# A change to a kernel

A Trainium2 kernel in raw Bass. Each change is traced through the code before it is run; then its result is given, and at the end why.

## The inputs

From the reference program:

~~~python
kernel_name = 'mk_seq_postln_d1_jaxref_r4_5884d6'
~~~

The reference program's inputs, by name, type and shape:

~~~text
L0_attn_x: float32 [4, 2048, 256]
L0_attn_W_in: float32 [256, 1024]
L0_attn_conv_w: float32 [512, 4]
L0_attn_conv_b: float32 [512]
L0_attn_W_x: float32 [512, 48]
L0_attn_W_dt: float32 [16, 512]
L0_attn_b_dt: float32 [512]
L0_attn_A_log: float32 [512, 16]
L0_attn_D: float32 [512]
L0_attn_W_out: float32 [512, 256]
L0_ffn_w_gate: int32 [768, 256]
L0_ffn_w_up: int32 [768, 256]
L0_ffn_w_down: int32 [256, 768]
~~~

## The kernel

This version passes the check below. Parts that the changes do not touch are left out, as marked.

~~~python
from contextlib import ExitStack
import numpy as np
import concourse.bass as bass
from concourse import mybir
F32 = mybir.dt.float32
F32R = mybir.dt.float32r
F16 = mybir.dt.float16
I32 = mybir.dt.int32
ALU = mybir.AluOpType
ACT = mybir.ActivationFunctionType
P = 128
T = 512
TT = T // P
KCONV = 4
HALO = KCONV - 1
LN_EPS = 1e-5
W_SCALE = 1.0 / 127.0
EXP_SET = "natural_log_exp_and_others"
SILU_SET = "silu_and_others"
FILL_AT = {"xin0": (-1, -1), "xin1": (0, 0), "xin2": (2, 3), "yt0": (4,), "yt1": (5,), "yt2": (5,), "conv0": (7,),
           "xin3": (8, 9), "yt3": (8,), "conv1": (11,), "o0": (13, 13, 14, 14), "o1": (14, 14, 14, 14),
           "o2": (16, 16, 16, 16), "o3": (16, 16, 17, 17), "conv2": (17,), "res0": (19, 19), "conv3": (21,),
# ... lines 23 to 28 left out
FILLS = list(FILL_AT)
FRONT = ("xin", "conv", "res", "dtb", "ct", "dt")
F_FILLS = [name for name in FILLS if name.rstrip("0123456789") in FRONT]
K_FILLS = [name for name in FILLS if name not in F_FILLS]
NF, NK = len(F_FILLS), len(K_FILLS)
F_AT = {name: n for n, name in enumerate(F_FILLS)}
K_AT = {name: n for n, name in enumerate(K_FILLS)}
FILL_BANKS, HT_BANKS = 3, 3
TURN_AT = (0, 0, 1, 2)
READ_AT = {"xin0": 2, "xin1": 4, "xin2": 6, "yt0": 7, "yt1": 7, "yt2": 7, "conv0": 10, "xin3": 13, "yt3": 9,
           "conv1": 16, "o0": 16, "o1": 17, "o2": 17, "o3": 18, "conv2": 22, "res0": 21, "conv3": 24, "res1": 27,
           "res2": 27, "x1t0": 32, "x1t1": 32, "res3": 32, "gate0": 33, "gate1": 34, "gate2": 36, "gate3": 37,
           "gate4": 37, "gate5": 38, "up0": 42, "dtb": 41, "up1": 42, "up2": 44, "dt0": 45, "dt1": 47, "ct": 48,
           "up3": 46, "up4": 48, "up5": 48, "dt2": 50, "down0": 54, "down1": 55, "dt3": 61, "down2": 62,
           "down3": 62}
BEAT = {"gate y": [10, 13, 13, 13], "times u": [49, 52, 55, 63], "first sum": [7, 8, 9, 10], "x1 low": [31, 31],
        "mean": [18, 62], "rstd": [20, 64], "shift": [20, 64], "norm": [23, 68], "silu u": 26, "silu gate": 39,
        "silu z": 54}
FIRST_FILLS = ["xin0", "xin1", "xin2", "xin3", "conv0", "res0", "conv1", "res1", "conv2", "res2", "conv3", "res3",
               "dtb", "dt0", "dt1", "dt2", "dt3", "ct"]
FIRST_AT = {name: n for n, name in enumerate(FIRST_FILLS)}
FIRST_BANKS = FILL_BANKS + HT_BANKS
assert sorted(FIRST_FILLS) == sorted(F_FILLS)
assert len(FIRST_FILLS) % FIRST_BANKS == 0
STORE_AT = max(BEAT["norm"][1] + 1 - 64, 0)
AHEAD = 4
SILUS = sorted(BEAT[name] for name in ("silu u", "silu z", "silu gate"))
assert all(b - a > AHEAD + 1 for a, b in zip(SILUS, SILUS[1:]))
def due(names, beat):
    return [name for name in names if READ_AT[name] == beat]
def tiles_due(kind, beat):
    return [n for n, at in enumerate(BEAT[kind]) if at == beat]
def mamba_swiglu(nc, x, x_t, w_in, conv_w, conv_b, w_x, w_dt, b_dt, a_log, d_skip, w_out, w_gate_t, w_up_t,
                 w_down_t, out):
    rows, DM = x.shape
    DI = w_out.shape[0]
    NS = a_log.shape[1]
    R = w_dt.shape[0]
    HID = w_down_t.shape[0]
    SEQ = 2048
    NCH = rows // T
    PER_SEQ = SEQ // T
    KK, DB, HB = DM // P, DI // P, HID // P
    NH = NS * DB
    NSUM = (NS - 1) * TT
    NHT = NS * TT
    PIECE = 2
    NB = NS // PIECE
# ... lines 77 to 79 left out
    XB, XC = 32, 64
    XD = XC + NS
    GROUP = P // KCONV
    GROUPS = P // GROUP
    DBU = 4
# ... lines 85 to 87 left out
    b_rows = nc.dram_tensor("b_rows", [NS, T], F32, kind="Internal").ap()
    with ExitStack() as ctx:
        def sb(name, shape, dt=F32):
            return ctx.enter_context(nc.sbuf_tensor(name, shape, dt))
        def bank(name):
            return ctx.enter_context(nc.psum_tensor(name, [P, T], F32))
        def sem(name):
            return ctx.enter_context(nc.semaphore(name))
# ... lines 96 to 117 left out
        du = sb("du", [P, 2, DB, T])
        xd = sb("xd", [XD, T])
        ct = sb("ct", [P, 2, TT, NS])
        brep = sb("brep", [P, 2, PIECE, T])
        dbu = sb("dbu", [P, DBU, T])
        da_ahead = sb("da_ahead", [P, AHEAD, T])
        h = sb("h", [P, 2, DB, T])
        carry = sb("carry", [P, 2, NS, DB])
        acc = sb("acc", [P, 2, TT, DI])
        kb = sb("kb", [P, HB, T])
        xr = sb("xr", [P, 2, TT, DM])
        x1t = sb("x1t", [P, 2, KK, T], F32R)
        row_sum, neg_mean, sq = sb("row_sum", [P, 2, TT]), sb("neg_mean", [P, TT]), sb("sq", [P, TT])
        rstd = sb("rstd", [P, TT])
        nmr = sb("nmr", [P, TT])
        da = [bank(f"da{n}") for n in range(2)]
        ht = [bank(f"ht{n}") for n in range(HT_BANKS)]
        fill_banks = [bank(f"fill{n}") for n in range(FILL_BANKS)]
        win_loaded, res_loaded = sem("win_loaded"), sem("res_loaded")
        conv_loaded, w_loaded = sem("conv_loaded"), sem("w_loaded")
        small_loaded = sem("small_loaded")
        ones_set = sem("ones_set")
        ident_zero, ident_ready, tiles_set = sem("ident_zero"), sem("ident_ready"), sem("tiles_set")
        taps_ready, a_exp, a_ready, w_ready = sem("taps_ready"), sem("a_exp"), sem("a_ready"), sem("w_ready")
        da_ready, dbu_ready, h_ready = sem("da_ready"), sem("dbu_ready"), sem("h_ready")
        ht_ready, acc_begun, acc_done = sem("ht_ready"), sem("acc_begun"), sem("acc_done")
        carry_saved, carry_reset = sem("carry_saved"), sem("carry_reset")
        first_loaded = [sem(f"first_loaded{m}") for m in range(DB)]
        eye_ready, xs_loaded = sem("eye_ready"), sem("xs_loaded")
        xt_loaded, fp_ready, xin_ready = sem("xt_loaded"), sem("fp_ready"), sem("xin_ready")
        res_raw, conv_raw, u_ready, z_ready = sem("res_raw"), sem("conv_raw"), sem("u_ready"), sem("z_ready")
        xd_ready, ct_ready, softplus_step = sem("xd_ready"), sem("ct_ready"), sem("softplus_step")
        relu_ready = sem("relu_ready")
        delta_ready, du_ready, b_written = sem("delta_ready"), sem("du_ready"), sem("b_written")
        b_loaded = [sem(f"b_loaded{n}") for n in range(2)]
        xr_loaded = [sem(f"xr_loaded{n}") for n in range(2)]
        kp_ready, skip_done = sem("kp_ready"), sem("skip_done")
        y_ready, res1_done = sem("y_ready"), sem("res1_done")
        high_cut, high_ready, low_ready = sem("high_cut"), sem("high_ready"), sem("low_ready")
        gate_raw, gate_ready, hid_ready = sem("gate_raw"), sem("gate_ready"), sem("hid_ready")
        res2_done, mean_ready, sq_done = sem("res2_done"), sem("mean_ready"), sem("sq_done")
        rstd_step, nmr_ready, x1_ready = sem("rstd_step"), sem("nmr_ready"), sem("x1_ready")
        o_ready, out_stored = sem("o_ready"), sem("out_stored")
        block = ctx.enter_context(nc.Block())
        def integers(n):
            return acc[:, n, :, :].rearrange("p t d -> p (t d)")[:, 0:KK * HID].rearrange("p (k n) -> p k n", k=KK)
        def high16(k):
            return kb[:, HB - KK + k, :].bitcast(F16)[:, 0:T]
        squares = kb[:, HB - 1, :].bitcast(mybir.dt.bfloat16).rearrange("p (t d) -> p t d", t=TT)
        def xt_place(c):
            return kb[:, 0:KK, :] if isinstance(c, int) and c == 1 else xt_s[:, :, :]
        def tap_rows(c, m, rows):
            if isinstance(c, int) and c == 0 and m:
                return (h[rows, 0, :, :], h[rows, 1, :, :], da_ahead[rows, :, :])[m - 1]
            return xs[rows, :, :]
        def after(eng, semaphore, value):
            if not isinstance(value, int) or value > 0:
                eng.wait_ge(semaphore, value)
        def fill_bank(name):
            return fill_banks[FILLS.index(name) % FILL_BANKS]
        def front_bank(c, name):
            if isinstance(c, int) and c == 0:
                return (fill_banks + ht)[FIRST_AT[name] % FIRST_BANKS]
            return fill_bank(name)
        def front_filled(c, name):
            if isinstance(c, int) and c == 0:
                return FIRST_AT[name] + 1
            return c * NF + (F_AT[name] + 1)
        def ahead(beat):
            for start in SILUS:
                if start < beat <= start + AHEAD:
                    return beat - start - 1
            return None
        def times_u(eng, unit, c, par, m):
            if m == 0:
                eng.wait_ge(u_ready, c + 1)
            d = delta[:, par, m, :]
            eng.wait_ge(relu_ready, c * DB + m + 1)
            eng.wait_ge(softplus_step, (c * DB + m + 1) * 3)
            unit.tensor_tensor(d, d, du[:, par, m, :], ALU.add).then_inc(delta_ready, 1)
            eng.wait_ge(delta_ready, c * DB + m + 1)
            unit.tensor_tensor(du[:, par, m, :], d, u[:, par, m, :], ALU.mult).then_inc(du_ready, 1)
        def steps(eng, step):
            step(0, 0, None)
            step(1, 1, None)
            with eng.Fori(0, (NCH - 4) // 2) as j:
                step(2 * j + 2, 0, j)
                step(2 * j + 3, 1, j)
            step(NCH - 2, 0, None)
            step(NCH - 1, 1, None)
        @block.sync
        def _(sp):
            def load_xt(c):
                sp.dma_start(xt_place(c), xt_v[:, :, bass.ds(c * T, T)]).then_inc(xt_loaded, 16)
            def tokens(flat, start):
                return flat[bass.ds(start, T * DM)].rearrange("(t p d) -> p t d", p=P, t=TT)
            def load_x(c, par):
                sp.dma_start(xr[:, par, :, :], tokens(x_flat, c * (T * DM))).then_inc(xr_loaded[par], 16)
            def store(c, par):
                sp.wait_ge(o_ready, TT * (c + 1))
                sp.dma_start(tokens(out_flat, c * (T * DM)), xr[:, par, :, :]).then_inc(out_stored, 16)
            def shift_xin(c, m):
                if m == 0 or isinstance(c, int) and c == 0:
                    sp.wait_ge(xin_ready, c * (DB + 1) + (m + 2))
                else:
                    sp.wait_ge(fp_ready, c * NF + (F_AT[f"conv{m - 1}"] + 1))
                for k in range(KCONV):
                    sp.dma_start(tap_rows(c, m, slice(k * GROUP, (k + 1) * GROUP)), xin[:, m, k:k + T])\
                        .then_inc(first_loaded[m] if isinstance(c, int) and c == 0 else xs_loaded, 16)
            def write_b(c):
                for half in range(2):
                    after(sp, b_loaded[half], 8 * NB * c)
                after(sp, xd_ready, 2 * c + 2)
                sp.dma_start(b_rows, xd[XB:XB + NS, :]).then_inc(b_written, 16)
            def spread_b(c, p, later=0):
                if p == 0:
# ... lines 234 to 248 left out
            sp.dma_start(wx_s[:, :, 0:R], w_x_v[:, :, 0:R]).then_inc(small_loaded, 16)
            sp.dma_start(wx_s[:, :, XB:XB + NS], w_x_v[:, :, R:R + NS]).then_inc(small_loaded, 16)
            sp.dma_start(wx_s[:, :, XC:XC + NS], w_x_v[:, :, R + NS:R + 2 * NS]).then_inc(small_loaded, 16)
            sp.dma_start(wdt_s[0:R, :], w_dt).then_inc(small_loaded, 16)
            sp.dma_start(wdt_s[R:R + 1, :], b_dt.rearrange("(a n) -> a n", a=1)).then_inc(small_loaded, 16)
# ... lines 254 to 266 left out
            SP_ORDER = [kind for _, kind in sorted(
# ... lines 268 to 274 left out
            def step(i, par, j):
                first, last = [isinstance(i, int) and i == c for c in (0, NCH - 1)]
                for kind, n in SP_ORDER:
                    if kind == "b":
                        spread_b(i, n)
                    elif kind == "next b" and not last:
                        spread_b(i, n, 1)
                    elif kind == "xin" and not last:
                        shift_xin(i + 1, n)
                    elif kind == "write b" and not last:
                        write_b(i + 1)
                    elif kind == "store" and not (isinstance(i, int) and i < 2):
                        store(i - 2, par)
                    elif kind == "load x" and not (isinstance(i, int) and i < 2):
                        sp.wait_ge(out_stored, 16 * (i - 1))
                        load_x(i, par)
                    elif kind == "xt" and not (isinstance(i, int) and i + 2 >= NCH):
                        after(sp, fp_ready, (i + 1) * NF + max(F_AT[name] for name in ("xin3", "res3")) + 1)
                        load_xt(i + 2)
            steps(sp, step)
            store(NCH - 2, NCH % 2)
            for t in range(TT):
                sp.wait_ge(o_ready, TT * (NCH - 1) + t + 1)
                sp.dma_start(out[(NCH - 1) * T + t * P:(NCH - 1) * T + (t + 1) * P, :], xr[:, (NCH - 1) % 2, t, :])\
                    .then_inc(out_stored, 16)
            sp.wait_ge(xt_loaded, 16 * NCH)
            sp.wait_ge(out_stored, 16 * (NCH - 1) + 16 * TT)
            sp.wait_ge(b_written, 16 * NCH)
        @block.tensor
        def _(pe):
# ... lines 305 to 343 left out
            def in_proj(c, name, m, k):
                if k == 0:
                    pe.wait_ge(xt_loaded, 16 * (c + 1))
                    wait_bank(c - 1, name)
                mm = nc.tensor.matmul(front_bank(c, name)[:, :], win_s[:, k, m * P:(m + 1) * P], xt_place(c)[:, k, :],
                                      start=(k == 0), stop=(k == KK - 1))
                if k == KK - 1:
                    mm.then_inc(fp_ready, 1)
# ... lines 352 to 371 left out
            def turn_c(c):
                pe.wait_ge(xd_ready, 2 * c + 2)
                wait_bank(c - 1, "ct")
                for t in range(TT):
                    mm = nc.tensor.matmul(front_bank(c, "ct")[:, t * NS:(t + 1) * NS], xd[XC:XC + NS, t * P:(t + 1) * P],
                                          ident[XC:XC + NS, XC:XC + NS], start=True, stop=True)
                mm.then_inc(fp_ready, 1)
            def dt_proj(c, name, m):
                pe.wait_ge(xd_ready, 2 * c + 2)
                wait_bank(c - 1, name)
                nc.tensor.matmul(front_bank(c, name)[:, :], wdt_s[:, m * P:(m + 1) * P], xd[0:R + 1, :],
                                 start=True, stop=True).then_inc(fp_ready, 1)
            def turn_sum(c, name, par, m):
                pe.wait_ge(acc_done, (c + 1) * NSUM)
                wait_bank(c + 1, name)
                for t in range(TT):
                    mm = nc.tensor.transpose(fill_bank(name)[:, t * P:(t + 1) * P],
                                             acc[:, par, t, m * P:(m + 1) * P], ident[:, :])
                mm.then_inc(kp_ready, 1)
# ... lines 391 to 398 left out
            def turn_x1(c, name, par, k):
                pe.wait_ge(x1_ready, (c + 1) * TT)
                wait_bank(c + 1, name)
                for t in range(TT):
                    mm = nc.tensor.transpose(fill_bank(name)[:, t * P:(t + 1) * P],
                                             xr[:, par, t, k * P:(k + 1) * P], ident[:, :])
                mm.then_inc(kp_ready, 1)
# ... lines 406 to 423 left out
            def fill_ahead(i, beat):
                for m in range(DB):
                    for k, at in enumerate(FILL_AT[f"xin{m}"]):
                        if at == beat - NH:
                            in_proj(i + 2, f"xin{m}", m, k)
# ... lines 429 to 460 left out
            def turn(i, q):
                n, t = q // TT, q % TT
                pe.wait_ge(h_ready, i * NH + (n + 1) * DB)
                before = ht_before(q)
                if 0 <= before < TT:
# ... lines 466 to 472 left out
            def ht_before(q):
                return q - HT_BANKS if q >= HT_BANKS else max(p for p in range(NHT) if (p - q) % HT_BANKS == 0) - NHT
            def turns(i, beat):
                n = beat // TT - 1
                for t in range(TT):
                    if TURN_AT[t] == beat % TT:
                        turn(i - 1 if n < 0 else i, (NS - 1 if n < 0 else n) * TT + t)
# ... lines 480 to 490 left out
            pe.wait_ge(small_loaded, 16 * 7)
            pe.wait_ge(tiles_set, 5)
            for m in range(DB):
                dt_b(0, 0, m)
# ... lines 495 to 505 left out
            def step(i, par, j):
                first, last = [isinstance(i, int) and i == c for c in (0, NCH - 1)]
                for beat in range(NH):
                    if not first or beat >= DB:
                        turns(i, beat)
                    fill(i, 1 - par, beat, not last, not first)
                    if not (isinstance(i, int) and i + 2 >= NCH):
                        fill_ahead(i, beat)
# ... lines 514 to 519 left out
        def _(act):
            def copy(dst, src):
                return nc.scalar.activation(dst, src, ACT.Copy)
            def front(c, par, beat, j):
                if beat == 0:
                    start = T + HALO * ((j + 1) % 2) if j is not None and par == 0 else T
                    after(act, xin_ready, c * (DB + 1))
                    copy(xin[:, :, 0:HALO], xin[:, :, bass.ds(start, HALO)]).then_inc(xin_ready, 1)
                read_front(c, par, due(F_FILLS, beat))
            def read_front(c, par, names):
                for name in names:
# ... lines 531 to 536 left out
                    elif name[:3] == "res":
                        after(act, y_ready, (c - 2) * DB + m + 1)
                        copy(z[:, par, m, :], b[:, :]).then_inc(res_raw, 1)
                    elif name[:4] == "conv":
                        after(act, skip_done, (c - 2) * DB + m + 1)
# ... lines 542 to 550 left out
                    else:
                        d = delta[:, par, m, :]
                        done = (c * DB + m) * 3
                        nc.scalar.activation(du[:, par, m, :], b[:, :], ACT.Relu).then_inc(relu_ready, 1)
                        nc.scalar.activation(d, b[:, :], ACT.Abs).then_inc(softplus_step, 1)
                        act.wait_ge(softplus_step, done + 1)
                        nc.scalar.activation(d, d, ACT.Exp, scale=-1.0).then_inc(softplus_step, 1)
                        act.wait_ge(softplus_step, done + 2)
                        nc.scalar.activation(d, d, ACT.Ln, bias=1.0).then_inc(softplus_step, 1)
            def silu_u(c, par):
                nc.scalar.preload_act_table_set(SILU_SET)
                act.wait_ge(conv_raw, (c + 1) * DB)
                nc.scalar.activation(u[:, par, :, :], u[:, par, :, :], ACT.Silu).then_inc(u_ready, 1)
                nc.scalar.preload_act_table_set(EXP_SET)
            def silu_g(c):
                nc.scalar.preload_act_table_set(SILU_SET)
                act.wait_ge(gate_raw, (c + 1) * HB)
                nc.scalar.activation(kb[:, :, :], kb[:, :, :], ACT.Silu).then_inc(gate_ready, 1)
                nc.scalar.preload_act_table_set(EXP_SET)
            def silu_z(c, par):
                nc.scalar.preload_act_table_set(SILU_SET)
                act.wait_ge(res_raw, (c + 1) * DB)
                nc.scalar.activation(z[:, par, :, :], z[:, par, :, :], ACT.Silu).then_inc(z_ready, 1)
                nc.scalar.preload_act_table_set(EXP_SET)
            def reciprocal_std(c, par, which):
                if which:
                    act.wait_ge(x1_ready, TT * (c + 1))
                elif isinstance(c, int):
                    after(act, o_ready, TT * c)
                act.wait_ge(mean_ready, 2 * c + which + 1)
                for t in range(TT):
                    nc.scalar.activation(squares[:, t, :], xr[:, par, t, :], ACT.Square, bias=neg_mean[:, t:t + 1],
                                         accum_out=sq[:, t:t + 1]).then_inc(sq_done, 1)
                act.wait_ge(sq_done, TT * (2 * c + which + 1))
                nc.scalar.activation(rstd[:, :], sq[:, :], ACT.Ln, bias=eps_s[:, 0:1], scale=1.0 / DM)\
                    .then_inc(rstd_step, 1)
                act.wait_ge(rstd_step, 2 * (2 * c + which) + 1)
                nc.scalar.activation(rstd[:, :], rstd[:, :], ACT.Exp, scale=-0.5).then_inc(rstd_step, 1)
            def normalise(c, par, which, done):
                act.wait_ge(nmr_ready, 2 * c + which + 1)
                for t in range(TT):
                    nc.scalar.activation(xr[:, par, t, :], xr[:, par, t, :], ACT.Identity, bias=nmr[:, t:t + 1],
                                         scale=rstd[:, t:t + 1]).then_inc(done, 1)
            def back(c, par, beat):
                alone = isinstance(c, int) and c == NCH - 1
                for name in due(K_FILLS, beat):
                    n = int(name[-1])
                    b = fill_bank(name)
                    if name[:3] == "x1t":
                        act.wait_ge(kp_ready, c * NK + K_AT[name] + 1)
                        copy(high16(n), b[:, :]).then_inc(high_cut, 1)
                        act.wait_ge(high_cut, c * KK + n + 1)
                        copy(x1t[:, 0, n, :], high16(n)).then_inc(high_ready, 1)
                    elif name[:4] == "gate":
                        act.wait_ge(kp_ready, c * NK + K_AT[name] + 1)
                        nc.scalar.activation(kb[:, n, :], b[:, :], ACT.Silu if alone else ACT.Copy, scale=W_SCALE)\
                            .then_inc(gate_raw, 1)
                    elif alone and (name[0] == "o" or name[:4] == "down"):
                        tile_norm(c, par, int(name[0] == "d"), n)
                if not alone:
                    norms(c, par, beat)
            def tile_norm(c, par, which, t):
# ... lines 613 to 615 left out
                else:
                    act.wait_ge(o_ready, TT * c)
                act.wait_ge(mean_ready, 2 * c + k + 1)
                nc.scalar.activation(h[:, which, t, 0:DM], xr[:, par, t, :], ACT.Square, bias=neg_mean[:, t:t + 1],
                                     accum_out=sq[:, t:t + 1]).then_inc(sq_done, 1)
                act.wait_ge(sq_done, TT * 2 * c + k + 1)
                nc.scalar.activation(rstd[:, t:t + 1], sq[:, t:t + 1], ACT.Ln, bias=eps_s[:, 0:1], scale=1.0 / DM)\
                    .then_inc(rstd_step, 1)
                act.wait_ge(rstd_step, 2 * (2 * c + k) + 1)
                nc.scalar.activation(rstd[:, t:t + 1], rstd[:, t:t + 1], ACT.Exp, scale=-0.5).then_inc(rstd_step, 1)
                act.wait_ge(nmr_ready, 2 * c + k + 1)
                nc.scalar.activation(xr[:, par, t, :], xr[:, par, t, :], ACT.Identity, bias=nmr[:, t:t + 1],
                                     scale=rstd[:, t:t + 1]).then_inc((x1_ready, o_ready)[which], 1)
            def norms(c, par, beat):
                for which in tiles_due("rstd", beat):
                    reciprocal_std(c, par, which)
                for which in tiles_due("norm", beat):
                    normalise(c, par, which, (x1_ready, o_ready)[which])
            def exp(i, par, beat):
                n, m = beat // DB, beat % DB
                if n == 0:
                    act.wait_ge(delta_ready, i * DB + m + 1)
                slot = ahead(beat)
                if slot is None:
                    dst, used = da[beat % 2], beat - 2
                    while ahead(used) is not None:
                        used -= 2
                else:
                    dst = da_ahead[:, slot, :]
                    window = SILUS.index(beat - slot - 1)
                    used = (SILUS[window - 1] - (0 if window else NH)) + 1 + slot
                after(act, h_ready, i * NH + used + 1)
                nc.scalar.activation(dst[:, :], delta[:, par, m, :], ACT.Exp, scale=a_s[:, m, n:n + 1])\
                    .then_inc(da_ready, 1)
            def begin_sum(i, par, q):
                act.wait_ge(ct_ready, i + 1)
                act.wait_ge(ht_ready, i * NHT + q + 1)
                nc.scalar.activation(acc[:, par, q, :], ht[q % HT_BANKS][:, :], ACT.Copy, scale=ct[:, par, q, 0:1])\
                    .then_inc(acc_begun, 1)
            nc.scalar.preload_act_table_set(SILU_SET)
            act.wait_ge(conv_loaded, 32)
            act.wait_ge(tiles_set, 5)
            copy(xin[:, :, 0:HALO], xin[:, :, T:T + HALO]).then_inc(xin_ready, 1)
            read_front(0, 0, FIRST_FILLS[:FIRST_AT["conv3"] + 1])
            act.wait_ge(conv_raw, DB)
            nc.scalar.activation(u[:, 0, :, :], u[:, 0, :, :], ACT.Silu).then_inc(u_ready, 1)
            read_front(0, 0, ["res3"])
            act.wait_ge(res_raw, DB)
            nc.scalar.activation(z[:, 0, :, :], z[:, 0, :, :], ACT.Silu).then_inc(z_ready, 1)
            nc.scalar.preload_act_table_set(EXP_SET)
            act.wait_ge(small_loaded, 16 * 7)
# ... lines 667 to 669 left out
            def step(i, par, j):
                first, last = [isinstance(i, int) and i == c for c in (0, NCH - 1)]
                for beat in range(NH):
                    if ahead(beat) is None:
                        exp(i, par, beat)
                    for t in tiles_due("first sum", beat):
                        begin_sum(i, par, t)
                    if not (isinstance(i, int) and i < 2):
                        norms(i - 2, par, NH + beat)
                    if not first:
                        back(i - 1, 1 - par, beat)
                    if not last:
                        front(i + 1, 1 - par, beat, j)
                    if beat in SILUS:
                        for b in range(beat + 1, beat + 1 + AHEAD):
                            exp(i, par, b)
                    if beat == BEAT["silu u"] and not last:
                        silu_u(i + 1, 1 - par)
                    if beat == BEAT["silu z"] and not last:
                        silu_z(i + 1, 1 - par)
                    if beat == BEAT["silu gate"] and not first:
                        silu_g(i - 1)
            steps(act, step)
            for beat in range(NH):
                if beat == READ_AT["gate0"]:
                    nc.scalar.preload_act_table_set(SILU_SET)
                norms(NCH - 2, NCH % 2, NH + beat)
                back(NCH - 1, (NCH - 1) % 2, beat)
                if beat == READ_AT["gate5"]:
                    nc.scalar.preload_act_table_set(EXP_SET)
        @block.gpsimd
        def _(pool):
            nc.gpsimd.memset(ident[:, :], 0.0).then_inc(ident_zero, 1)
            pool.wait_ge(ident_zero, 1)
            nc.gpsimd.affine_select(out=ident[:, :], in_=ident[:, :], compare_op=ALU.not_equal, fill=1.0, base=0,
                                    pattern=[[-1, P]], channel_multiplier=1).then_inc(ident_ready, 1)
            def gate_y(c, par, m):
                if m == 0:
                    pool.wait_ge(z_ready, c + 1)
                pool.wait_ge(skip_done, c * DB + m + 1)
                nc.gpsimd.tensor_tensor(kb[:, m, :], kb[:, m, :], z[:, par, m, :], ALU.mult).then_inc(y_ready, 1)
            def times_b(i, par, beat):
                n, m = beat // DB, beat % DB
                if n == 0:
                    pool.wait_ge(du_ready, i * DB + m + 1)
                if n % PIECE == 0 and m == 0:
                    piece = n // PIECE
                    pool.wait_ge(b_loaded[piece % 2], 8 * NB * i + 16 * (piece // 2 + 1))
                after(pool, h_ready, i * NH + beat + 1 - DBU)
                nc.gpsimd.tensor_tensor(dbu[:, beat % DBU, :], du[:, par, m, :],
                                        brep[:, n // PIECE % 2, n % PIECE, :], ALU.mult).then_inc(dbu_ready, 1)
            def step(i, par, j):
                first, last = [isinstance(i, int) and i == c for c in (0, NCH - 1)]
                for beat in range(NH):
                    times_b(i, par, beat)
                    for m in [] if first else tiles_due("gate y", beat):
                        gate_y(i - 1, 1 - par, m)
                    for m in [] if last else tiles_due("times u", beat):
                        times_u(pool, nc.gpsimd, i + 1, 1 - par, m)
            steps(pool, step)
        @block.vector
        def _(dve):
            def residual(c, par, name, which):
                n, t = K_AT[name], int(name[-1])
                dve.wait_ge(kp_ready, c * NK + n + 1)
                nc.vector.scalar_tensor_tensor(out=xr[:, par, t, :], in0=fill_bank(name)[:, 0:DM], scalar=1.0,
                                               in1=xr[:, par, t, :], op0=ALU.mult, op1=ALU.add,
                                               accum_out=row_sum[:, which, t:t + 1])\
                    .then_inc((res1_done, res2_done)[which], 1)
            def minus_mean(c, which):
                dve.wait_ge((res1_done, res2_done)[which], (c + which + 1) * TT)
                if which:
                    dve.wait_ge(nmr_ready, 2 * c + 1)
                nc.vector.tensor_scalar(neg_mean[:, :], row_sum[:, which, :], -1.0 / DM, None, ALU.mult)\
                    .then_inc(mean_ready, 1)
            def shift(c, which):
                dve.wait_ge(rstd_step, 2 * (2 * c + which + 1))
                nc.vector.scalar_tensor_tensor(out=nmr[:, :], in0=neg_mean[:, :], scalar=1.0, in1=rstd[:, :],
                                               op0=ALU.mult, op1=ALU.mult).then_inc(nmr_ready, 1)
            def back(c, par, beat):
                alone = isinstance(c, int) and c == NCH - 1
                for name in due(K_FILLS, beat):
                    n, m = K_AT[name], int(name[-1])
                    if name[:2] == "yt":
                        dve.wait_ge(kp_ready, c * NK + n + 1)
                        nc.vector.scalar_tensor_tensor(out=kb[:, m, :], in0=u[:, par, m, :], scalar=d_s[:, m:m + 1],
                                                       in1=fill_bank(name)[:, :], op0=ALU.mult, op1=ALU.add)\
                            .then_inc(skip_done, 1)
                        if alone:
                            dve.wait_ge(z_ready, c + 1)
                            dve.wait_ge(skip_done, c * DB + m + 1)
                            nc.vector.tensor_tensor(kb[:, m, :], kb[:, m, :], z[:, par, m, :], ALU.mult)\
                                .then_inc(y_ready, 1)
                    elif name[:2] == "up":
                        if alone:
                            dve.wait_ge(gate_raw, c * HB + m + 1)
                        else:
                            dve.wait_ge(gate_ready, c + 1)
                        dve.wait_ge(kp_ready, c * NK + n + 1)
                        nc.vector.scalar_tensor_tensor(out=kb[:, m, :], in0=fill_bank(name)[:, :], scalar=W_SCALE,
                                                       in1=kb[:, m, :], op0=ALU.mult, op1=ALU.mult)\
                            .then_inc(hid_ready, 1)
                    elif name[0] == "o":
                        if m == 0:
                            dve.wait_ge(xr_loaded[par], 8 * (c - par) + 16)
                        residual(c, par, name, 0)
                        if alone:
                            tile_shift(c, 0, m)
                    elif name[:4] == "down":
                        residual(c, par, name, 1)
                        if alone:
                            tile_shift(c, 1, m)
                for k in tiles_due("x1 low", beat):
                    dve.wait_ge(high_cut, c * KK + k + 1)
                    nc.vector.tensor_tensor(x1t[:, 1, k, :], fill_bank(f"x1t{k}")[:, :], high16(k), ALU.subtract)\
                        .then_inc(low_ready, 1)
                if not alone:
                    norms(c, beat)
            def tile_shift(c, which, t):
                k = which * TT + t
                dve.wait_ge((res1_done, res2_done)[which], (c + which) * TT + t + 1)
                if which:
                    dve.wait_ge(nmr_ready, 2 * c + TT)
                nc.vector.tensor_scalar(neg_mean[:, t:t + 1], row_sum[:, which, t:t + 1], -1.0 / DM, None, ALU.mult)\
                    .then_inc(mean_ready, 1)
                dve.wait_ge(rstd_step, 2 * (2 * c + k + 1))
                nc.vector.scalar_tensor_tensor(out=nmr[:, t:t + 1], in0=neg_mean[:, t:t + 1], scalar=1.0,
                                               in1=rstd[:, t:t + 1], op0=ALU.mult, op1=ALU.mult)\
                    .then_inc(nmr_ready, 1)
            def norms(c, beat):
                for which in tiles_due("mean", beat):
                    minus_mean(c, which)
                for which in tiles_due("shift", beat):
                    shift(c, which)
            def scan(i, beat):
                n, m = beat // DB, beat % DB
                slot = ahead(beat)
                dve.wait_ge(da_ready, i * NH + beat + 1)
                dve.wait_ge(dbu_ready, i * NH + beat + 1)
                after(dve, ht_ready, i * NHT + (n - 1) * TT)
                after(dve, carry_saved, i * NS + n - 1)
                nc.vector.tensor_tensor_scan(h[:, n % 2, m, :], da[beat % 2][:, :] if slot is None
                                             else da_ahead[:, slot, :], dbu[:, beat % DBU, :],
                                             carry[:, 1, n, m:m + 1], ALU.mult, ALU.add).then_inc(h_ready, 1)
            def save_carry(i, n):
                dve.wait_ge(h_ready, i * NH + (n + 1) * DB)
                nc.vector.tensor_copy(carry[:, 1, n, :], h[:, n % 2, :, T - 1]).then_inc(carry_saved, 1)
            def sum_states(i, par, q):
                n, t = q // TT, q % TT
                if n == 0:
                    return
                dve.wait_ge(ht_ready, i * NHT + q + 1)
                if n == 1:
                    dve.wait_ge(acc_begun, i * TT + t + 1)
                else:
                    dve.wait_ge(acc_done, i * NSUM + q - 2 * TT + 1)
                nc.vector.scalar_tensor_tensor(out=acc[:, par, t, :], in0=ht[q % HT_BANKS][:, :],
                                               scalar=ct[:, par, t, n:n + 1], in1=acc[:, par, t, :],
                                               op0=ALU.mult, op1=ALU.add).then_inc(acc_done, 1)
            nc.vector.memset(carry[:, :, :, :], 0.0).then_inc(tiles_set, 1)
            nc.vector.memset(xin[:, :, T:T + 2 * HALO], 0.0).then_inc(tiles_set, 1)
            nc.vector.memset(wx_s[:, :, R:XB], 0.0).then_inc(tiles_set, 1)
            nc.vector.memset(wx_s[:, :, XB + NS:XC], 0.0).then_inc(tiles_set, 1)
            nc.vector.memset(ones_row[:, :], 0.0).then_inc(ones_set, 1)
            dve.wait_ge(ones_set, 1)
            nc.vector.memset(ones_row[0:XB, :], 1.0).then_inc(ones_set, 1)
            dve.wait_ge(ones_set, 2)
            nc.vector.memset(ones_row[0:R, :], 0.0).then_inc(ones_set, 1)
            dve.wait_ge(ones_set, 3)
            nc.vector.memset(eps_s[:, :], LN_EPS).then_inc(tiles_set, 1)
            nc.vector.memset(row_sum[:, :, :], 0.0).then_inc(res2_done, TT)
            dve.wait_ge(res2_done, TT)
            dve.wait_ge(tiles_set, 5)
            dve.wait_ge(ident_ready, 1)
            dve.wait_ge(conv_loaded, 32)
            for k in range(KCONV):
                rows = slice(k * GROUP, (k + 1) * GROUP)
                nc.vector.tensor_copy(eye[rows, :], ident[rows, rows]).then_inc(eye_ready, 1)
            dve.wait_ge(eye_ready, KCONV)
            for m in range(DB):
# ... lines 850 to 853 left out
            for n, w in enumerate((wg_s, wu_s)):
                nc.vector.tensor_copy(w[:, :, :], integers(n).bitcast(I32)).then_inc(w_ready, 1)
            nc.vector.tensor_scalar(wd_s[:, :, :], wd_s[:, :, :].bitcast(I32), W_SCALE, None, ALU.mult)\
                .then_inc(w_ready, 1)
            dve.wait_ge(a_exp, 1)
            nc.vector.tensor_scalar(a_s[:, :, :], a_s[:, :, :], -1.0, None, ALU.mult).then_inc(a_ready, 1)
            for m in range(DB):
                times_u(dve, nc.vector, 0, 0, m)
            def step(i, par, j):
                first = isinstance(i, int) and i == 0
                if not first:
                    save_carry(i - 1, NS - 1)
                if j is not None and par == 0:
                    dve.wait_ge(carry_saved, i * NS)
                    nc.vector.tensor_copy(carry[:, 1, :, :], carry[:, bass.ds((j + 1) % 2, 1), :, :])\
                        .then_inc(carry_reset, 1)
                    dve.wait_ge(carry_reset, j + 1)
                for beat in range(NH):
                    scan(i, beat)
                    if beat >= DB and beat % DB == 1:
                        save_carry(i, beat // DB - 1)
                    if beat > DB:
                        sum_states(i, par, beat - DB - 1)
                    elif not first:
                        sum_states(i - 1, 1 - par, NHT - DB - 1 + beat)
                    if not (isinstance(i, int) and i < 2):
                        norms(i - 2, NH + beat)
                    if not first:
                        back(i - 1, 1 - par, beat)
            steps(dve, step)
            for q in range(NHT - DB - 1, NHT):
                sum_states(NCH - 1, (NCH - 1) % 2, q)
            for beat in range(NH):
                norms(NCH - 2, NH + beat)
                back(NCH - 1, (NCH - 1) % 2, beat)
def groups_apart(w):
    xin, res = w[:, :w.shape[1] // 2], w[:, w.shape[1] // 2:]
    xin = xin.reshape(w.shape[0], -1, KCONV, P // KCONV).swapaxes(2, 3).reshape(xin.shape)
    return np.concatenate([xin, res], axis=1)
def taps_first(w):
    group = P // KCONV
    return w.reshape(-1, group, KCONV).transpose(2, 1, 0).reshape(P, -1)
def kernel(L0_attn_x, L0_attn_W_in, L0_attn_conv_w, L0_attn_conv_b, L0_attn_W_x, L0_attn_W_dt, L0_attn_b_dt,
# ... lines 897 to 902 left out
    rows = x.reshape(-1, x.shape[-1])
# ... lines 904 to 914 left out
    args = [nc.dram_tensor(name, a.shape, mb.dt.from_np(a.dtype), kind="ExternalInput").ap()
            for name, a in arrays.items()]
    out = nc.dram_tensor("out", rows.shape, mb.dt.from_np(rows.dtype), kind="ExternalOutput").ap()
# ... lines 918 to 921 left out
~~~

## The check

Each version is built for the chip and then run in the instruction-level simulator with its race detector on. The run must end, and the outputs must be finite and agree with the reference within bounds. A version can fail by a data race, a semaphore race, a deadlock, NaN or inf, wrong values, a read of memory that it has not written, or a refusal by the build. The simulator fills memory that was never written with NaN and refuses most reads of bytes that still belong to an earlier tile.

## Change 1, to the kernel above

~~~diff
--- before.py
+++ after.py
@@ -42,8 +42,7 @@
            "up3": 46, "up4": 48, "up5": 48, "dt2": 50, "down0": 54, "down1": 55, "dt3": 61, "down2": 62,
            "down3": 62}
 BEAT = {"gate y": [10, 13, 13, 13], "times u": [49, 52, 55, 63], "first sum": [7, 8, 9, 10], "x1 low": [31, 31],
-        "mean": [18, 62], "rstd": [20, 64], "shift": [20, 64], "norm": [23, 68], "silu u": 26, "silu gate": 39,
-        "silu z": 54}
+        "mean": [18, 62], "rstd": [20, 64], "shift": [22, 66], "norm": [24, 68], "silu uz": 33, "silu gate": 39}
 FIRST_FILLS = ["xin0", "xin1", "xin2", "xin3", "conv0", "res0", "conv1", "res1", "conv2", "res2", "conv3", "res3",
                "dtb", "dt0", "dt1", "dt2", "dt3", "ct"]
 FIRST_AT = {name: n for n, name in enumerate(FIRST_FILLS)}
@@ -51,8 +50,9 @@
 assert sorted(FIRST_FILLS) == sorted(F_FILLS)
 assert len(FIRST_FILLS) % FIRST_BANKS == 0
 STORE_AT = max(BEAT["norm"][1] + 1 - 64, 0)
-AHEAD = 4
-SILUS = sorted(BEAT[name] for name in ("silu u", "silu z", "silu gate"))
+AHEAD = 2
+SILUS = sorted(BEAT[name] for name in ("silu uz", "silu gate"))
+SAVE_AT = 3
 assert all(b - a > AHEAD + 1 for a, b in zip(SILUS, SILUS[1:]))
 def due(names, beat):
     return [name for name in names if READ_AT[name] == beat]
@@ -121,8 +121,8 @@
         brep = sb("brep", [P, 2, PIECE, T])
         dbu = sb("dbu", [P, DBU, T])
         da_ahead = sb("da_ahead", [P, AHEAD, T])
-        h = sb("h", [P, 2, DB, T])
-        carry = sb("carry", [P, 2, NS, DB])
+        h = sb("h", [P, 2, DB, T + 1])
+        carry = sb("carry", [P, NS, DB])
         acc = sb("acc", [P, 2, TT, DI])
         kb = sb("kb", [P, HB, T])
         xr = sb("xr", [P, 2, TT, DM])
@@ -141,7 +141,7 @@
         taps_ready, a_exp, a_ready, w_ready = sem("taps_ready"), sem("a_exp"), sem("a_ready"), sem("w_ready")
         da_ready, dbu_ready, h_ready = sem("da_ready"), sem("dbu_ready"), sem("h_ready")
         ht_ready, acc_begun, acc_done = sem("ht_ready"), sem("acc_begun"), sem("acc_done")
-        carry_saved, carry_reset = sem("carry_saved"), sem("carry_reset")
+        carry_saved, zeros_set = sem("carry_saved"), sem("zeros_set")
         first_loaded = [sem(f"first_loaded{m}") for m in range(DB)]
         eye_ready, xs_loaded = sem("eye_ready"), sem("xs_loaded")
         xt_loaded, fp_ready, xin_ready = sem("xt_loaded"), sem("fp_ready"), sem("xin_ready")
@@ -168,7 +168,7 @@
             return kb[:, 0:KK, :] if isinstance(c, int) and c == 1 else xt_s[:, :, :]
         def tap_rows(c, m, rows):
             if isinstance(c, int) and c == 0 and m:
-                return (h[rows, 0, :, :], h[rows, 1, :, :], da_ahead[rows, :, :])[m - 1]
+                return (h[rows, 0, :, 0:T], h[rows, 1, :, 0:T], dbu[rows, :, :])[m - 1]
             return xs[rows, :, :]
         def after(eng, semaphore, value):
             if not isinstance(value, int) or value > 0:
@@ -557,21 +557,26 @@
                         nc.scalar.activation(d, d, ACT.Exp, scale=-1.0).then_inc(softplus_step, 1)
                         act.wait_ge(softplus_step, done + 2)
                         nc.scalar.activation(d, d, ACT.Ln, bias=1.0).then_inc(softplus_step, 1)
-            def silu_u(c, par):
+            def silu_uz(c, par):
                 nc.scalar.preload_act_table_set(SILU_SET)
                 act.wait_ge(conv_raw, (c + 1) * DB)
                 nc.scalar.activation(u[:, par, :, :], u[:, par, :, :], ACT.Silu).then_inc(u_ready, 1)
+                act.wait_ge(res_raw, (c + 1) * DB)
+                nc.scalar.activation(z[:, par, :, :], z[:, par, :, :], ACT.Silu).then_inc(z_ready, 1)
                 nc.scalar.preload_act_table_set(EXP_SET)
             def silu_g(c):
                 nc.scalar.preload_act_table_set(SILU_SET)
                 act.wait_ge(gate_raw, (c + 1) * HB)
                 nc.scalar.activation(kb[:, :, :], kb[:, :, :], ACT.Silu).then_inc(gate_ready, 1)
                 nc.scalar.preload_act_table_set(EXP_SET)
-            def silu_z(c, par):
-                nc.scalar.preload_act_table_set(SILU_SET)
-                act.wait_ge(res_raw, (c + 1) * DB)
-                nc.scalar.activation(z[:, par, :, :], z[:, par, :, :], ACT.Silu).then_inc(z_ready, 1)
-                nc.scalar.preload_act_table_set(EXP_SET)
+            def minus_mean(c, which):
+                act.wait_ge((res1_done, res2_done)[which], (c + which + 1) * TT)
+                if which:
+                    act.wait_ge(nmr_ready, 2 * c + 1)
+                elif isinstance(c, int):
+                    after(act, nmr_ready, 2 * c)
+                nc.scalar.activation(neg_mean[:, :], row_sum[:, which, :], ACT.Copy, scale=-1.0 / DM)\
+                    .then_inc(mean_ready, 1)
             def reciprocal_std(c, par, which):
                 if which:
                     act.wait_ge(x1_ready, TT * (c + 1))
@@ -627,6 +632,8 @@
                 nc.scalar.activation(xr[:, par, t, :], xr[:, par, t, :], ACT.Identity, bias=nmr[:, t:t + 1],
                                      scale=rstd[:, t:t + 1]).then_inc((x1_ready, o_ready)[which], 1)
             def norms(c, par, beat):
+                for which in tiles_due("mean", beat):
+                    minus_mean(c, which)
                 for which in tiles_due("rstd", beat):
                     reciprocal_std(c, par, which)
                 for which in tiles_due("norm", beat):
@@ -683,10 +690,8 @@
                     if beat in SILUS:
                         for b in range(beat + 1, beat + 1 + AHEAD):
                             exp(i, par, b)
-                    if beat == BEAT["silu u"] and not last:
-                        silu_u(i + 1, 1 - par)
-                    if beat == BEAT["silu z"] and not last:
-                        silu_z(i + 1, 1 - par)
+                    if beat == BEAT["silu uz"] and not last:
+                        silu_uz(i + 1, 1 - par)
                     if beat == BEAT["silu gate"] and not first:
                         silu_g(i - 1)
             steps(act, step)
@@ -718,15 +723,42 @@
                 after(pool, h_ready, i * NH + beat + 1 - DBU)
                 nc.gpsimd.tensor_tensor(dbu[:, beat % DBU, :], du[:, par, m, :],
                                         brep[:, n // PIECE % 2, n % PIECE, :], ALU.mult).then_inc(dbu_ready, 1)
+            def shift(c, which):
+                pool.wait_ge(mean_ready, 2 * c + which + 1)
+                pool.wait_ge(rstd_step, 2 * (2 * c + which + 1))
+                nc.gpsimd.tensor_tensor(nmr[:, :], neg_mean[:, :], rstd[:, :], ALU.mult).then_inc(nmr_ready, 1)
+            def save_carry(i, n, ends):
+                start = T - 1 + ends
+                pool.wait_ge(h_ready, i * NH + (n + 1) * DB)
+                nc.gpsimd.tensor_copy(carry[:, n, :], h[:, n % 2, :, bass.ds(start, 1)].rearrange("p m o -> p (m o)"))\
+                    .then_inc(carry_saved, 1)
             def step(i, par, j):
                 first, last = [isinstance(i, int) and i == c for c in (0, NCH - 1)]
+                if j is None:
+                    ends, ended = [int(c % PER_SEQ == PER_SEQ - 1) for c in (i, i - 1)]
+                else:
+                    ends, ended = ((j + 1) % 2, 0) if par else (0, j % 2)
                 for beat in range(NH):
                     times_b(i, par, beat)
+                    n = beat // DB - 1
+                    if beat % DB == SAVE_AT and n >= 0:
+                        save_carry(i, n, ends)
+                    elif beat == SAVE_AT and not first:
+                        save_carry(i - 1, NS - 1, ended)
+                    for which in [] if first else tiles_due("shift", beat):
+                        shift(i - 1, which)
+                    for which in [] if isinstance(i, int) and i < 2 else tiles_due("shift", NH + beat):
+                        shift(i - 2, which)
                     for m in [] if first else tiles_due("gate y", beat):
                         gate_y(i - 1, 1 - par, m)
                     for m in [] if last else tiles_due("times u", beat):
                         times_u(pool, nc.gpsimd, i + 1, 1 - par, m)
+            nc.gpsimd.memset(h[:, :, :, T:T + 1], 0.0).then_inc(zeros_set, 1)
+            pool.wait_ge(zeros_set, 1)
             steps(pool, step)
+            for beat in range(NH):
+                for which in tiles_due("shift", NH + beat):
+                    shift(NCH - 2, which)
         @block.vector
         def _(dve):
             def residual(c, par, name, which):
@@ -736,16 +768,6 @@
                                                in1=xr[:, par, t, :], op0=ALU.mult, op1=ALU.add,
                                                accum_out=row_sum[:, which, t:t + 1])\
                     .then_inc((res1_done, res2_done)[which], 1)
-            def minus_mean(c, which):
-                dve.wait_ge((res1_done, res2_done)[which], (c + which + 1) * TT)
-                if which:
-                    dve.wait_ge(nmr_ready, 2 * c + 1)
-                nc.vector.tensor_scalar(neg_mean[:, :], row_sum[:, which, :], -1.0 / DM, None, ALU.mult)\
-                    .then_inc(mean_ready, 1)
-            def shift(c, which):
-                dve.wait_ge(rstd_step, 2 * (2 * c + which + 1))
-                nc.vector.scalar_tensor_tensor(out=nmr[:, :], in0=neg_mean[:, :], scalar=1.0, in1=rstd[:, :],
-                                               op0=ALU.mult, op1=ALU.mult).then_inc(nmr_ready, 1)
             def back(c, par, beat):
                 alone = isinstance(c, int) and c == NCH - 1
                 for name in due(K_FILLS, beat):
@@ -783,8 +805,6 @@
                     dve.wait_ge(high_cut, c * KK + k + 1)
                     nc.vector.tensor_tensor(x1t[:, 1, k, :], fill_bank(f"x1t{k}")[:, :], high16(k), ALU.subtract)\
                         .then_inc(low_ready, 1)
-                if not alone:
-                    norms(c, beat)
             def tile_shift(c, which, t):
                 k = which * TT + t
                 dve.wait_ge((res1_done, res2_done)[which], (c + which) * TT + t + 1)
@@ -796,11 +816,6 @@
                 nc.vector.scalar_tensor_tensor(out=nmr[:, t:t + 1], in0=neg_mean[:, t:t + 1], scalar=1.0,
                                                in1=rstd[:, t:t + 1], op0=ALU.mult, op1=ALU.mult)\
                     .then_inc(nmr_ready, 1)
-            def norms(c, beat):
-                for which in tiles_due("mean", beat):
-                    minus_mean(c, which)
-                for which in tiles_due("shift", beat):
-                    shift(c, which)
             def scan(i, beat):
                 n, m = beat // DB, beat % DB
                 slot = ahead(beat)
@@ -808,12 +823,9 @@
                 dve.wait_ge(dbu_ready, i * NH + beat + 1)
                 after(dve, ht_ready, i * NHT + (n - 1) * TT)
                 after(dve, carry_saved, i * NS + n - 1)
-                nc.vector.tensor_tensor_scan(h[:, n % 2, m, :], da[beat % 2][:, :] if slot is None
+                nc.vector.tensor_tensor_scan(h[:, n % 2, m, 0:T], da[beat % 2][:, :] if slot is None
                                              else da_ahead[:, slot, :], dbu[:, beat % DBU, :],
-                                             carry[:, 1, n, m:m + 1], ALU.mult, ALU.add).then_inc(h_ready, 1)
-            def save_carry(i, n):
-                dve.wait_ge(h_ready, i * NH + (n + 1) * DB)
-                nc.vector.tensor_copy(carry[:, 1, n, :], h[:, n % 2, :, T - 1]).then_inc(carry_saved, 1)
+                                             carry[:, n, m:m + 1], ALU.mult, ALU.add).then_inc(h_ready, 1)
             def sum_states(i, par, q):
                 n, t = q // TT, q % TT
                 if n == 0:
@@ -826,7 +838,7 @@
                 nc.vector.scalar_tensor_tensor(out=acc[:, par, t, :], in0=ht[q % HT_BANKS][:, :],
                                                scalar=ct[:, par, t, n:n + 1], in1=acc[:, par, t, :],
                                                op0=ALU.mult, op1=ALU.add).then_inc(acc_done, 1)
-            nc.vector.memset(carry[:, :, :, :], 0.0).then_inc(tiles_set, 1)
+            nc.vector.memset(carry[:, :, :], 0.0).then_inc(tiles_set, 1)
             nc.vector.memset(xin[:, :, T:T + 2 * HALO], 0.0).then_inc(tiles_set, 1)
             nc.vector.memset(wx_s[:, :, R:XB], 0.0).then_inc(tiles_set, 1)
             nc.vector.memset(wx_s[:, :, XB + NS:XC], 0.0).then_inc(tiles_set, 1)
@@ -861,30 +873,18 @@
                 times_u(dve, nc.vector, 0, 0, m)
             def step(i, par, j):
                 first = isinstance(i, int) and i == 0
-                if not first:
-                    save_carry(i - 1, NS - 1)
-                if j is not None and par == 0:
-                    dve.wait_ge(carry_saved, i * NS)
-                    nc.vector.tensor_copy(carry[:, 1, :, :], carry[:, bass.ds((j + 1) % 2, 1), :, :])\
-                        .then_inc(carry_reset, 1)
-                    dve.wait_ge(carry_reset, j + 1)
                 for beat in range(NH):
                     scan(i, beat)
-                    if beat >= DB and beat % DB == 1:
-                        save_carry(i, beat // DB - 1)
                     if beat > DB:
                         sum_states(i, par, beat - DB - 1)
                     elif not first:
                         sum_states(i - 1, 1 - par, NHT - DB - 1 + beat)
-                    if not (isinstance(i, int) and i < 2):
-                        norms(i - 2, NH + beat)
                     if not first:
                         back(i - 1, 1 - par, beat)
             steps(dve, step)
             for q in range(NHT - DB - 1, NHT):
                 sum_states(NCH - 1, (NCH - 1) % 2, q)
             for beat in range(NH):
-                norms(NCH - 2, NH + beat)
                 back(NCH - 1, (NCH - 1) % 2, beat)
 def groups_apart(w):
     xin, res = w[:, :w.shape[1] // 2], w[:, w.shape[1] // 2:]
~~~

### Trace

1. The hunks in order.
- `BEAT`: "shift" moves to [22, 66], "norm" to [24, 68]; "silu u" and "silu z" merge into "silu uz" at 33.
- `AHEAD` 4 to 2, `SILUS` two entries, `SAVE_AT = 3`.
- `h` gains a column T; `carry` loses its leading 2.
- `carry_reset` goes, `zeros_set` comes.
- `tap_rows`: chunk 0 uses `h[..., 0:T]` and `dbu` in place of `da_ahead`.
- ACT: `silu_uz`; `minus_mean` (`neg_mean`, `row_sum`, `mean_ready`), called from ACT's `norms`.
- Pool: `shift` (`nmr`, `nmr_ready`), `save_carry` (`carry`, `carry_saved`), a memset of `h[:, :, :, T:T + 1]`, and tail shifts for NCH-2.
- DVE: loses `minus_mean`, `shift`, `norms`, `save_carry` and the carry reset.

2. Look-ahead slots. `SILUS` is [33, 39], and 6 > 3 satisfies the assert. Beats 34, 35, 40 and 41 are ahead. Beat 36 takes da[0]: `used` is 34, which is ahead, so it becomes 32, the true last user. Beat 42 goes 40, then 38. Beat 34's slot 0 gets `used` = 39 - 64 + 1 = -24, which is beat 40 of the previous chunk. Beat 40's gets 33 + 1 = 34. All four reuse waits name the right reader.

3. `silu_uz` at beat 33. conv3 is read at 24 and res3 at 32, both by ACT's own `front`, so `conv_raw` and `res_raw` are due. Pool's first `times_u` is at 49. dtb is read at 41; its fill position is in a left-out line, but a PE wait on `u_ready` would need ACT only through beat 33. Gate reads at 33 precede it in program order on ACT. Nothing printed forms a cycle.

4. Does `dbu` as a tap buffer meet Pool's first write? Pool's `times_b(0, 0)` waits `du_ready` 1. That follows `times_u` on DVE, which waits `u_ready` 1, which follows `act.wait_ge(conv_raw, DB)`, after all conv results were read from PSUM. The tap reads are over. `dbu` is [P, 4, T], the shape that `da_ahead` had. The `h` taps stop at T, so the memset of column T is disjoint from them.

5. Carry semantics. For j=0, i=2 gives ends 0 and ended 0; i=3 gives `(0+1)%2` = 1, the end of a four-chunk sequence. For j=1, i=4 gives ended 1, matching chunk 3; i=5 gives ends 0. At an end, start is T, the zero column, so the next sequence starts from 0. Pool writes that column and waits `zeros_set` before any copy.

6. Carry ordering. `save_carry(i, n)` runs at Pool beat 4n+7, and n=15 runs at beat 3 of the next chunk, so counts rise in order: n=14 at beat 63, then n=15. `scan` for n waits `i * NS + n - 1`, which means that n-2 of this chunk is saved: exactly the `h` half it overwrites. At n=0 that is i*16-1, i.e. n=14 of the previous chunk. The carry it reads, (i-1, n), is count (i-1)*16+n+1, lower still. Pool at beat 4n+7 needs `h_ready` 4n+4, already needed by `times_b`; DVE needs the save only at beat 4n+8. No cycle.

7. The final unsaved waits. The last chunk's n=14 save is waited on by nobody, and `tile_norm` writes `h[:, which, t, 0:DM]`. With ends = 1 that save reads column 512, outside 0:DM. No overlap.

8. Operands. Pool's `tensor_tensor` and `tensor_copy` are SBUF to SBUF; ACT's Copy with an immediate scale is already in use. The `"p m o -> p (m o)"` merge has a size-1 `o`; whether the builder merges it over a step of 513 is builder behaviour, not a finding.

9. Ordinary norms. ACT at 18 waits `res1_done` from DVE's o3 at beat 18; DVE's scan there needs exp(18), issued earlier in that ACT beat. Pool at 22 waits the ACT rstd of beat 20, after giving dbu 22. ACT's normalise waits `nmr_ready`. Reuse of `neg_mean`: for which=1 ACT waits `nmr_ready` 2c+1. For which=0 with a register c no wait is emitted, but the normalise of chunk c-1 at beat 4 of the same step already waited 2c. Reuse of `nmr` by Pool follows `rstd_step`, later on ACT than the normalise that read it. These close.

10. `mean_ready` now has two incrementing engines. ACT's last ordinary increment is for NCH-2 at beat 62 of step NCH-1; DVE's first is in the tail. Exp(63) follows on ACT, and DVE's scan 63 waits its `da_ready`. The Trainium skill's PSUM page states ACT's queue is strict FIFO, so ACT's increment comes before DVE's. The counts hold.

11. Tail, `neg_mean`. The mean for NCH-2, which=1, is written at beat 62, but its readers come later. ACT's Squares (`bias=neg_mean[:, t:t + 1]`) run in tail beat 0, from rstd at 64; Pool's `shift(NCH-2, 1)` reads `neg_mean[:, :]` in tail beat 2. Both follow exp(63), so step 10's edge does not cover them. DVE then writes `neg_mean[:, t:t + 1]` in `tile_shift(NCH-1, 0, 0)` at tail beat 16. What orders that write after those reads?

12. Waits on DVE before it. Removed: `norms(NCH - 2, NH + beat)`, whose `shift` held `dve.wait_ge(rstd_step, 2 * (2 * c + which + 1))` and read `neg_mean` on DVE itself. That wait covered the Squares, and the DVE read sat on the same queue before the residual that `tile_shift` waits for. Left for which=0: `dve.wait_ge((res1_done, res2_done)[which], ...)`, raised by DVE's own residual; the `nmr_ready` wait is only under `if which:`. Its `rstd_step` wait comes after the write.

13. Indirect paths.
- yt: `kp_ready`, from PE's `turn_sum`, which waits `acc_done` (DVE).
- `z_ready` NCH: ACT beat 33 of step NCH-2.
- `skip_done`: DVE itself.
- o0: `xr_loaded` for NCH-1, whose SP load waits `out_stored` 16*(NCH-2), stores through NCH-3 only.
- Bank release in the tail: no front fills follow, and ACT's last fill-bank reads (gate5, beat 38) precede exp(63).

The bodies of `out_proj` and `wait_bank` are left out; no printed line carries ACT's tail beat 0 or Pool's tail beat 2 to DVE.

14. The later tail accesses. `nmr` in `tile_shift` follows `rstd_step` from `tile_norm`, which waited `o_ready` TT*c, so it follows the old normalise. `rstd` columns are ACT's own, behind that same wait. Only `neg_mean` lost its edge.

15. Weighing. Carry, look-ahead slots, taps and ordinary norms hold. The exposed access is DVE's write of `neg_mean` in the last chunk against the Pool and ACT reads for the chunk before it, with the ordering wait removed along with DVE's `norms`. Real timing may keep them apart, but a race detector looks for an ordering. The forecast is a data race on `neg_mean`; the main doubt is an edge inside the left-out PE lines.

Verdict before the run: it fails with a data race (chance of passing: 27 in 100).

### Result

The version failed with a data race.

~~~text
RaceCondition: Single-core race (core 0)
WRITE(neg_mean) without proper synchronization with prior op READ(neg_mean) which is Pool instruction #1497, but this WRITE is only synchronized with Pool instructions through #1495.
Prior Instruction I-8718 :  PL TensorTensor wait:S[rstd_step]>=60 out=[dt.float32@nmr_set:[[4, 128], [1, 4]]] in=[dt.float32@neg_mean_set:[[4, 128], [1, 4]], dt.float32@rstd_set:[[4, 128], [1, 4]]] op=AluOpType.mult  update:S[nmr_ready]++1
Current Instruction I-12729 : DVE TensorScalarPtr wait:S[res1_done]>=61 out=[dt.float32@neg_mean_set:[[4, 128], [1, 1]]] in=[dt.float32@row_sum_set:[[8, 128], [1, 1]], -0.00390625] op0=AluOpType.mult reverse0=False op1=AluOpType.bypass reverse1=False apply_transpose=False is_tensor_scalar_addr=False is_scalar_tensor_tensor=False is_tensor_tensor_scan=False negate_second_output=False  update:S[mean_ready]++1
~~~

## Trying a fix

Steps 11 and 12 found it: `rstd_step`>=60 marks `shift(14, 1)` on Pool, `res1_done`>=61 marks DVE's `tile_shift(15, 0, 0)`. DVE needs `nmr_ready` 30, that is `2 * c`, before writing `neg_mean`; Pool's wait on `rstd_step` also covers the Squares.

~~~diff
--- before.py
+++ after.py
@@ -809,6 +809,5 @@
                 k = which * TT + t
                 dve.wait_ge((res1_done, res2_done)[which], (c + which) * TT + t + 1)
-                if which:
-                    dve.wait_ge(nmr_ready, 2 * c + TT)
+                dve.wait_ge(nmr_ready, 2 * c + which * TT)
                 nc.vector.tensor_scalar(neg_mean[:, t:t + 1], row_sum[:, which, t:t + 1], -1.0 / DM, None, ALU.mult)\
                     .then_inc(mean_ready, 1)
~~~

Count 30 of `nmr_ready` comes only from Pool's last shift, which follows both readers of `neg_mean`. That shift needs ACT's tail beat 0 and nothing from DVE's tail, so no cycle appears. For `which` = 1 the count stays `2 * c + TT`. DVE's own later increments follow the counted ones. The remaining risk is a second race behind the first, in the new column of `h` or in left-out lines. Chance of passing: 85 in 100.

The patched version passed the check.

The patched version passed the check; it was not run on a chip. The patch cures the fault: DVE now waits for a completed Pool `shift` before it writes. The run does not test the ACT Squares apart from the Pool read. For `which` = 0 the waits at `t` 1 to 3 ask again for a count already reached. The moved work stays on ACT and Pool; DVE's first last-chunk write can no longer run ahead of Pool's last ordinary shift.

## Why change 1 failed

A write on one engine needs a path of waits from the completion of each earlier read of the same bytes on another engine; a wait on the writer's own increments gives none. The rule comes from the message. Before the change, DVE's own queue put the read ahead of the residual whose increment of `res1_done` DVE awaits in `tile_shift`, so that wait covered the read.

The Trainium skill's overview calls unsynchronised concurrent access a real hazard, so a chip could get a wrong `nmr` if DVE ran ahead; not run, and the timing may make it rare.

The trace in hindsight. The forecast was right. Steps 11 and 12 decided it, and they hold. Step 13 rested partly on the left-out `out_proj` and `wait_bank`; the message settles that doubt for Pool's read. It does not name the ACT Squares that step 11 also exposes; their race is likely, and the patched version's wait covers them through `rstd_step`. The pass bears out that the other changes, such as the carry and the look-ahead slots, hid no second fault that the check finds.

To carry over. When a reader of a shared buffer moves to another engine, check every later writer on any engine, the special last-chunk path included, for a path of waits that replaces the queue order and the semaphore wait that left with the reader.
